# A change to a kernel

A Trainium2 kernel in raw Bass. Each change is traced through the code before it is run; then its result is given, and at the end why.

## The inputs

The reference program's inputs, by name, type and shape:

~~~text
x: float32 [6250, 128]
src: int32 [100000]
dst: int32 [100000]
L0_gnn_W: float32 [128, 128]
L0_gnn_att_src: float32 [8, 16]
L0_gnn_att_dst: float32 [8, 16]
L0_gnn_bias: float32 [128]
L0_gnn_bn_gamma: float32 [128]
L0_gnn_bn_beta: float32 [128]
L1_gnn_W: float32 [128, 128]
L1_gnn_b: float32 [128]
L1_gnn_gamma: float32 [128]
L1_gnn_beta: float32 [128]
L2_gnn_W_pre: float32 [256, 128]
L2_gnn_b_pre: float32 [128]
L2_gnn_W_post: float32 [1664, 128]
L2_gnn_b_post: float32 [128]
L2_gnn_W_lin: float32 [128, 128]
L2_gnn_b_lin: float32 [128]
L2_gnn_gamma: float32 [128]
L2_gnn_beta: float32 [128]
L3_gnn_W_l: float32 [128, 128]
L3_gnn_b_l: float32 [128]
L3_gnn_W_r: float32 [128, 128]
L3_gnn_b_r: float32 [128]
L3_gnn_att: float32 [128]
L3_gnn_bias: float32 [128]
~~~

## The kernel

This version passes the check below. Parts that the changes do not touch are left out, as marked.

~~~python
import concourse.bass as bass
from concourse import mybir
from contextlib import ExitStack
import math
F32, I32, BF16 = mybir.dt.float32, mybir.dt.int32, mybir.dt.bfloat16
ALU, ACT, AX = mybir.AluOpType, mybir.ActivationFunctionType, mybir.AxisListType
P = 128
D = 128
N = 6250
E = 100000
TILES = -(-N // P)
LAST = N - (TILES - 1) * P
CHUNKS = -(-E // P)
# ... lines 14 to 16 left out
GROUPS = -(-(CHUNKS + TILES - 1) // GROUP)
STEPS = GROUPS * GROUP
IT = -(-(STEPS + GROUP) // P)
SPAD = IT * P
SLOTS = GROUP * P
# ... lines 22 to 27 left out
SRC_ROWS = 125
SRC_COLS = E // SRC_ROWS
COUNTED = 16
# ... lines 31 to 33 left out
CH = 4
NCH = -(-TILES // CH)
PNA_PARTS = 13
def whole_program_tensors(nc, ctx):
    g = {}
    def sb(name, shape, dt):
        g[name] = ctx.enter_context(nc.sbuf_tensor(name, shape, dt))
    g["gathered"] = [ctx.enter_context(nc.semaphore(f"gathered{b}")) for b in range(4)]
# ... lines 42 to 54 left out
    sb("end_idx", [P, TILES], I32)
# ... lines 56 to 62 left out
    sb("WF", [P, PNA_PARTS, D], F32)
# ... lines 64 to 89 left out
def wait_alone(eng, sem, value, stood):
    if isinstance(value, int) and value <= 0:
        return
    eng.wait_ge(sem, value)
    if not isinstance(value, int):
        eng.sem_inc(stood, 1)
# ... lines 96 to 131 left out
def build_steps(nc, g, x, src, dst, w):
    with ExitStack() as ctx:
        def sb(name, shape, dt):
            return ctx.enter_context(nc.sbuf_tensor(name, shape, dt))
        sem = Semaphores(nc, ctx, "")
# ... lines 137 to 145 left out
        before = sb("before", [P, IT, SPAD], BF16)
# ... lines 147 to 167 left out
        part = sb("part", [SRC_ROWS, SRC_COLS], I32)
# ... lines 169 to 229 left out
        with nc.Block() as block:
            @block.gpsimd
            def _(pool):
# ... lines 233 to 248 left out
                for k in range(IT):
                    pool.indirect_dma_start(
                        out=edges[:, k, :], out_offset=None, in_=g["step_rows"][:, :],
                        in_offset=bass.IndirectOffsetOnAxis(ap=chunk_i[:, k:k + 1], axis=0)).then_inc(gathered, 16)
# ... lines 253 to 256 left out
            def _(sp):
# ... lines 258 to 263 left out
                sp.dma_start(tail[0:1, 0:TAIL], src[FULL * P:E].unsqueeze(0)).then_inc(tail_in, 16)
                sp.dma_start(tail[0:1, P:P + TAIL], dst[FULL * P:E].unsqueeze(0)).then_inc(tail_in, 16)
# ... lines 266 to 272 left out
                sp.dma_start(last_dst[FULL - whole * P:CHUNKS - whole * P, whole:whole + 1],
                             dst[E - 1:E].unsqueeze(0)).then_inc(last_in, 16)
# ... lines 275 to 282 left out
                sp.dma_start(g["keys"][0:P].unsqueeze(0), padrow[:]).then_inc(keys_out, 16)
                sp.dma_start(g["keys"][P + SPAD * P:2 * P + SPAD * P].unsqueeze(0), padrow[:]).then_inc(keys_out, 16)
# ... lines 285 to 294 left out
            def _(act):
# ... lines 296 to 301 left out
                for k in range(PNA_PARTS):
                    turned_in(k)
                    act.wait_ge(w_product, k + 1)
                    nc.scalar.copy(g["WF"][:, k, :], ps_t[:, 2, 0:D]).then_inc(w_done, 1)
# ... lines 306 to 311 left out
                nc.scalar.activation(g["b3"][:, D:D + 1], ps_t[:, 2, 1:2], ACT.Copy, scale=SLOPE).then_inc(w_done, 1)
# ... lines 313 to 316 left out
            def _(dve):
# ... lines 318 to 326 left out
                def tell_apart():
                    V.tensor_copy(iota_rep[:], ints[0:SRC_ROWS, 0:P].unsqueeze(2).to_broadcast([SRC_ROWS, P, COUNTED])).then_inc(split, 1)
                    dve.wait_ge(raw_in, 16)
                    V.tensor_single_scalar(part[:], raw[:], P - 1, op=ALU.bitwise_and).then_inc(split, 1)
                    dve.wait_ge(split, 2)
                    V.tensor_copy(lo_f[:], part[:]).then_inc(split, 1)
                    dve.wait_ge(split, 3)
                    V.tensor_single_scalar(part[:], raw[:], 7, op=ALU.logical_shift_right).then_inc(split, 1)
                    dve.wait_ge(split, 4)
                    V.tensor_copy(hi_f[:], part[:]).then_inc(split, 1)
                counts_made = [0]
                def onehot(count):
                    for i in range(counts_made[0], counts_made[0] + count):
                        cols = slice(i * COUNTED, (i + 1) * COUNTED)
# ... lines 341 to 401 left out
                V.tensor_tensor(v[:], key[:], key[:, :, 0:1].to_broadcast([P, IT, P]), ALU.is_equal).then_inc(first_step, 1)
                dve.wait_ge(first_step, 3)
                V.tensor_tensor(v[:], v[:], carried_own[:].unsqueeze(2).to_broadcast([P, IT, P]), ALU.mult).then_inc(first_step, 1)
# ... lines 405 to 412 left out
                for k in range(IT):
                    dve.wait_ge(counted, 2 + k)
                    cols = slice(k * P, (k + 1) * P)
# ... lines 416 to 423 left out
            def _(pe):
# ... lines 425 to 467 left out
                nc.tensor.matmul(ps_t[:, 2, 1:2], b_l[:].to_broadcast([D, P]), g["att"][:], start=True, stop=True).then_inc(w_product, 1)
# ... lines 469 to 483 left out
def per_feature(v, tiles=TILES):
    return v.unsqueeze(1).to_broadcast([P, tiles, v.shape[1]])
def norm_matmul(nc, g, name, H, W, NC, evacuate, loads=(), stores=(), column=None):
# ... lines 487 to 489 left out
    with ExitStack() as ctx:
        sem = Semaphores(nc, ctx, name)
# ... lines 492 to 494 left out
        if W is not None:
            HT = ctx.enter_context(nc.sbuf_tensor(name + "_ht", [P, TG, P], F32))
            TP = ctx.enter_context(nc.psum_tensor(name + "_tp", [P, 2, 2, 512], F32))
            OP = ctx.enter_context(nc.psum_tensor(name + "_op", [P, len(banks), 512], F32))
# ... lines 499 to 511 left out
        def tiles(i):
            return slice(i * TG, (i + 1) * TG)
# ... lines 514 to 603 left out
class ResidualNorm:
    def __init__(self, nc, g, ctx, name, norm, ch, products, rows_ring, residual=True):
# ... lines 606 to 608 left out
        def sb(n, shape, dt=F32):
            return ctx.enter_context(nc.sbuf_tensor(name + n, shape, dt))
        self.sem = sem = Semaphores(nc, ctx, name)
# ... lines 612 to 650 left out
    def tiles(self, j):
        return slice(j * self.ch, min((j + 1) * self.ch, TILES))
    def width(self, j):
        return min((j + 1) * self.ch, TILES) - j * self.ch
    def cols(self, j):
        return slice(j * self.ch * P, min((j + 1) * self.ch, TILES) * P)
# ... lines 657 to 665 left out
        V = self.nc.vector
# ... lines 667 to 679 left out
    def apply(self, act, j):
        act.wait_ge(self.col_ready, 1)
        cols = self.UT[:, self.cols(j)]
        self.nc.scalar.activation(cols, cols, ACT.Relu, bias=self.shf[:], scale=self.scl[:]).then_inc(self.applied, 1)
# ... lines 684 to 690 left out
    def add(self, dve, j):
        X = self.g["X"][:, self.tiles(j), :].rearrange("p t d -> p (t d)")
        dve.wait_ge(self.tb_done, j + 1)
        self.nc.vector.tensor_tensor(X, self.TB[:, j % 2, 0:self.width(j) * P], X, ALU.add).then_inc(self.x_in, 1)
    def statistics(self, dve, j):
        V = self.nc.vector
# ... lines 697 to 705 left out
    def row_root(self, pool, j):
# ... lines 707 to 710 left out
        pool.tensor_tensor(rstd, rstd, self.g["mhalf"][:, 0:self.width(j)], ALU.pow).then_inc(self.root, 1)
# ... lines 712 to 725 left out
    def add_rows(self, pool, j):
        X = self.g["X"][:, self.tiles(j), :]
        pool.wait_ge(self.h_done, j + 1)
        pool.tensor_tensor(X, X, self.H[:, j % self.R, 0:self.width(j), :], ALU.add).then_inc(self.xh_done, 1)
# ... lines 730 to 735 left out
    def turned_in(self, act, j, out=None):
# ... lines 737 to 740 left out
        self.nc.scalar.copy(out, self.TP[:, j % 2, 0:self.width(j) * P].rearrange("p (u n) -> p u n", n=P)).then_inc(self.ht_in, 1)
class Count:
    def __init__(self, eng, sem, before):
        self.eng, self.sem, self.n = eng, sem, before
# ... lines 745 to 748 left out
def gather_step(g, pool, table, out, step, gathered):
    pool.indirect_dma_start(out=out, out_offset=None, in_=table,
                            in_offset=bass.IndirectOffsetOnAxis(ap=g["src_idx"][:, step:step + 1], axis=0)).then_inc(gathered, 16)
# ... lines 752 to 754 left out
class SoftmaxParts:
    def __init__(self, nc, g, ctx, name, heads, ACC, scaled, onehot_type=F32):
# ... lines 757 to 759 left out
        def sb(n, shape, dt=F32):
            return ctx.enter_context(nc.sbuf_tensor(name + n, shape, dt))
        self.sem = sem = Semaphores(nc, ctx, name)
        self.LR = sb("LR", [P, 2, SLOTS], BF16)
        self.MS = sb("MS", [heads, 2, SLOTS], BF16)
# ... lines 765 to 785 left out
        self.masks_in = [sem(f"masks_in{b}") for b in range(2)]
        self.start = sem("start")
        self.stood = sem("stood")
# ... lines 789 to 811 left out
    def rows_in(self, sp):
        def locrow(k, c):
            sp.dma_start(self.LR[:, c, :], self.g["row_loc"][bass.ds(k * SLOTS, SLOTS)].partition_broadcast(P)).then_inc(self.locrow_in[c], 16)
        def body(k, i, b):
# ... lines 816 to 820 left out
            for t, row in ((self.MS, "row_start"), (self.ME, "row_end")):
                sp.dma_start(t[:, c, :], self.g[row][bass.ds(k * SLOTS, SLOTS)].partition_broadcast(self.heads)).then_inc(self.masks_in[c], 16)
        in_groups_of_four(sp, body)
    def prepare(self, dve):
        V = self.nc.vector
# ... lines 826 to 832 left out
        V, c = self.nc.vector, b % 2
# ... lines 834 to 837 left out
    def node_slots(self, act, k, i, b, read):
# ... lines 839 to 842 left out
        self.nc.scalar.activation(self.SQ[:], self.LR[:, c, :], ACT.Square, bias=self.g["iota_col"][:], scale=-1.0).then_inc(self.sq_done, 1)
        wait_alone(act, self.sq_done, k + 1, self.stood)
        wait_alone(act, read, k - 1, self.stood)
        self.nc.scalar.activation(self.ST[:, c, :], self.SQ[:], ACT.Relu, bias=self.g["ones"][:, 0:1], scale=-1.0).then_inc(self.st_done, 1)
    def running_maxima(self, dve, k, i, b):
        V, p = self.nc.vector, b % 2
        last, CM, drop = self.last, self.CM, self.drop
        dve.wait_ge(self.masks_in[p], 32 * (2 * i + b // 2 + 1))
        dve.wait_ge(self.scores_done, k + 1)
        V.tensor_tensor_scan(out=self.ET[:], data0=self.MS[:, p, :], data1=self.ET[:],
                             initial=last[:, 1 - p:2 - p], op0=ALU.add, op1=ALU.max).then_inc(self.maxima_step, 1)
        dve.wait_ge(self.lf_done, k + 1)
        V.tensor_scalar(self.OH[:], self.g["iota_row"][0:self.heads, :], self.LF[:, p:p + 1], None, ALU.is_equal)
        V.tensor_scalar(self.cont[:], self.MS[:, p, 0:1], -0.5, None, ALU.is_ge).then_inc(self.maxima_step, 1)
        dve.wait_ge(self.maxima_step, 3 * k + 2)
        V.tensor_tensor_scan(out=CM[:, ::-1], data0=self.ME[:, p, ::-1], data1=self.ET[:, ::-1],
                             initial=-BIG, op0=ALU.add, op1=ALU.max).then_inc(self.cm_step, 1)
        V.tensor_copy(last[:, p:p + 1], self.ET[:, SLOTS - 1:SLOTS]).then_inc(self.cm_done, 1)
# ... lines 861 to 864 left out
    def edge_nodes(self, k, b):
        self.nc.scalar.copy(self.LOC[:, b, :], self.g["loc"][:, bass.ds(k * GROUP, GROUP)]).then_inc(self.loc_in, 1)
# ... lines 867 to 877 left out
        V, h = self.nc.vector, self.heads
# ... lines 879 to 886 left out
    def accumulate(self, dve, k, tiles, between=()):
# ... lines 888 to 893 left out
        V, ACC, R, h = self.nc.vector, self.ACC, self.R, self.heads
# ... lines 895 to 897 left out
        for cols in self.scaled:
# ... lines 899 to 915 left out
    def close(self, dve):
        dve.wait_ge(self.acc_done, self.changes * GROUPS + 1)
# ... lines 918 to 921 left out
def gat_pass(nc, g, table, destination, ACC):
    heads, hd, AC = HEADS, HF, ACC.shape[2]
    WC = D + heads
    with ExitStack() as ctx:
        def sb(n, shape, dt=F32):
            return ctx.enter_context(nc.sbuf_tensor("e0_" + n, shape, dt))
        parts = SoftmaxParts(nc, g, ctx, "e0_", heads, ACC, (slice(0, D), slice(D, WC)), BF16)
        sem = parts.sem
        G = sb("G", [P, 4, GROUP, WC])
        S = sb("S", [P, 2, GROUP, P])
# ... lines 932 to 954 left out
        with nc.Block() as block:
# ... lines 956 to 962 left out
            def _(act):
# ... lines 964 to 968 left out
                def onehots(k, b):
# ... lines 970 to 978 left out
                    nc.scalar.activation(S[:, b % 2], APART[:], ACT.Relu, bias=g["ones"][:, 0:1], scale=-1.0).then_inc(s_done, 1)
# ... lines 980 to 991 left out
            def _(dve):
# ... lines 993 to 1015 left out
                def score_sums(k, i, b, part):
# ... lines 1017 to 1019 left out
                    else:
                        dve.wait_ge(summed, 3 * k + part)
# ... lines 1022 to 1098 left out
def gatv2_pass(nc, g, table, minus_xr, ACC, att):
    AC = D + 1
    HALF = GROUP // 2
    with ExitStack() as ctx:
        def sb(n, shape, dt=F32):
            return ctx.enter_context(nc.sbuf_tensor("v_" + n, shape, dt))
        sem = Semaphores(nc, ctx, "v_")
# ... lines 1106 to 1110 left out
        MS = sb("MS", [GROUP, 2, P], BF16)
# ... lines 1112 to 1115 left out
        S = sb("S", [P, 2, GROUP, P])
        RH = sb("RH", [P, GROUP, AC])
        PW = sb("PW", [P, 2 * GROUP])
        cols = sb("cols", [P, GROUP])
# ... lines 1120 to 1126 left out
        own = sb("own", [GROUP, P])
# ... lines 1128 to 1140 left out
        last_row, before = ROWS[0:1, 160:160 + GROUP], ROWS[0:GROUP, 192:193]
# ... lines 1142 to 1144 left out
        masks_in = [sem(f"masks_in{c}") for c in range(2)]
# ... lines 1146 to 1148 left out
        stood = sem("stood")
# ... lines 1150 to 1180 left out
        with nc.Block() as block:
# ... lines 1182 to 1190 left out
            def _(sp):
# ... lines 1192 to 1195 left out
                def body(k, i, b):
                    c = b % 2
                    wait(sp, st_done, k - 1)
                    sp.dma_start(LR[:, c, :], g["row_loc"][bass.ds(k * SLOTS, SLOTS)].partition_broadcast(P)).then_inc(locrow_in[c], 16)
                    wait(sp, drop_done, k - 1)
                    for t, row in ((MS, "row_start"), (ME, "row_end"), (MF, "row_first")):
                        sp.dma_start(t[:, c, :], g[row][bass.ds(k * SLOTS, SLOTS)].rearrange("(s e) -> s e", e=P)).then_inc(masks_in[c], 16)
                in_groups_of_four(sp, body)
            @block.scalar
            def _(act):
# ... lines 1206 to 1210 left out
                def node_slots(k, i, b):
# ... lines 1212 to 1215 left out
                    nc.scalar.activation(SQ[:], LR[:, c, :], ACT.Square, bias=g["iota_col"][:], scale=-1.0).then_inc(sq_done, 1)
                    wait_alone(act, sq_done, k + 1, stood)
                    wait_alone(act, nx_done, 2 * (k - 1), stood)
                    nc.scalar.activation(ST[:, c, :], SQ[:], ACT.Relu, bias=g["ones"][:, 0:1], scale=-1.0).then_inc(st_done, 1)
# ... lines 1220 to 1228 left out
                def weighted_rows(k, b):
# ... lines 1230 to 1233 left out
                    for s in range(GROUP):
                        wait_alone(act, mm_done, GROUP * (k - 1) + s + 1, stood)
                        nc.scalar.activation(RH[:, s, :], G[:, b, s, 0:AC], ACT.Copy, scale=PW[:, s:s + 1]).then_inc(rh_done, 1)
# ... lines 1237 to 1252 left out
            def _(dve):
# ... lines 1254 to 1273 left out
                def maxima_in_steps(k, i, b):
                    c = b % 2
                    dve.wait_ge(masks_in[c], 48 * (2 * i + b // 2 + 1))
# ... lines 1277 to 1295 left out
                def maxima(k, b):
# ... lines 1297 to 1299 left out
                    V.scalar_tensor_tensor(CM[:], MF[:, c, :], before, own[:], ALU.add, ALU.max).then_inc(cm_done, 1)
# ... lines 1301 to 1303 left out
                def columns_out(k, b):
                    dve.wait_ge(columns_done, k + 1)
                    V.tensor_tensor(cols[:], columns, G[:, b, :, D + 1], ALU.add).then_inc(cols_in, 1)
                def factors_of_nodes(k, b):
                    dve.wait_ge(pw_done, k + 1)
                    V.tensor_tensor(R[:, b % 2, :], PW[:, GROUP:2 * GROUP], others[:, bass.ds(k * GROUP, GROUP)], ALU.max).then_inc(r_done, 1)
# ... lines 1310 to 1346 left out
                dve.wait_ge(acc_done, PARTS + 1 + GROUP * GROUPS)
            @block.tensor
            def _(pe):
                def tiles_of(k):
                    return load_tiles(nc, mybir.EngineType.PE, g["tile_row"], k * GROUP, GROUP)
                def destinations(k, b, tiles, h):
# ... lines 1353 to 1356 left out
                    for s in range(HALF):
                        step = h * HALF + s
                        for part in range(3):
                            ins = nc.tensor.matmul(NX[:, s * P:(s + 1) * P],
                                                   XR[:, bass.ds(tiles[step], 1), part, :].rearrange("p o d -> p (o d)"),
                                                   ST[:, b % 2, step * P:(step + 1) * P], start=(part == 0), stop=(part == 2))
# ... lines 1363 to 1376 left out
                def step_scores(k):
                    wait_alone(pe, cols_in, k + 1, stood)
                    nc.tensor.transpose(scores, cols[:], g["eye"][:]).then_inc(sc_done, 1)
# ... lines 1380 to 1385 left out
                def turn_weights(k):
# ... lines 1387 to 1389 left out
                    nc.tensor.matmul(factors, fac[:].to_broadcast([GROUP, P]), g["eye"][0:GROUP, 0:GROUP], start=True, stop=True)
# ... lines 1391 to 1410 left out
                def body(k, i, b):
# ... lines 1412 to 1424 left out
                    if not (isinstance(k, int) and k >= GROUPS - 2):
# ... lines 1426 to 1430 left out
                    if not (isinstance(k, int) and k >= GROUPS - 2):
                        destinations(k + 2, b, tiles, 0)
                in_groups_of_four(pe, body)
                sums(GROUPS - 1, GROUPS - 1, range(GROUP))
        sem.clear()
        for b in range(4):
            g["rows_gathered"][b] += 16 * GROUP * (GROUPS // 4)
def sum_pass(nc, g, table, ACC):
# ... lines 1439 to 1441 left out
    with ExitStack() as ctx:
        sem = Semaphores(nc, ctx, name)
        G = ctx.enter_context(nc.sbuf_tensor(name + "G", [P, 2, GROUP, AC], F32))
        S = ctx.enter_context(nc.sbuf_tensor(name + "S", [P, 2, GROUP, P], F32))
        steps = ctx.enter_context(nc.sbuf_tensor(name + "steps", [P, SPAD], I32))
        ends = ctx.enter_context(nc.sbuf_tensor(name + "ends", [P, SPAD, 2], F32))
# ... lines 1448 to 1451 left out
        stood = sem("p_stood")
# ... lines 1453 to 1460 left out
        with nc.Block() as block:
            @block.gpsimd
            def _(pool):
                for k in range(GROUPS):
# ... lines 1465 to 1470 left out
            def _(act):
                act.wait_ge(ends_made, 2)
                def body(k, i, b):
                    wait_alone(act, mm_done, k - 1, stood)
                    nc.scalar.copy(G[:, b, :, D + 1:AC], ends[:, bass.ds(k * GROUP, GROUP), :]).then_inc(ends_in, 1)
                in_groups_of_two(act, body)
            @block.vector
            def _(dve):
                V = nc.vector
                def add(k, b):
                    tiles = load_tiles(nc, mybir.EngineType.DVE, g["tile_row"], k * GROUP, GROUP)
                    dve.wait_ge(mm_done, k + 1)
                    for s, t in enumerate(tiles):
                        dst = ACC[:, bass.ds(t, 1), :].rearrange("p o c -> p (o c)")
# ... lines 1485 to 1490 left out
                V.tensor_scalar(ends[:, :, 1], g["loc_end"][:], 0.0, g["iota_col"][:], ALU.is_ge, ALU.mult).then_inc(ends_made, 1)
                dve.wait_ge(numbered, 1)
                V.scalar_tensor_tensor(ends[:, :, 0], g["loc_end"][:], 0.0, steps[:], ALU.is_ge, ALU.mult).then_inc(ends_made, 1)
                dve.wait_ge(nodes_in, 1)
                def body(k, i, b):
                    wait(dve, mm_done, k - 1)
                    V.tensor_tensor(S[:, b], *onehot_rows(NODES, g["loc"], k), ALU.is_equal).then_inc(s_done, 1)
                    if not (isinstance(k, int) and k == 0):
                        add(k - 1, 1 - b)
                in_groups_of_two(dve, body)
                add(GROUPS - 1, 1)
                dve.wait_ge(acc_done, GROUP * GROUPS + 1)
            @block.tensor
            def _(pe):
                pe.wait_ge(start, 1)
                def body(k, i, b):
                    wait(pe, acc_done, 1 + GROUP * (k - 1) if not isinstance(k, int) or k >= 2 else 0)
# ... lines 1508 to 1516 left out
        for b in range(2):
            g["rows_gathered"][b] += 16 * GROUP * (GROUPS // 2)
def moments_pass(nc, g, table, extremes, ACC):
# ... lines 1520 to 1522 left out
    with ExitStack() as ctx:
        def sb(n, shape, dt=F32):
            return ctx.enter_context(nc.sbuf_tensor(name + n, shape, dt))
        sem = Semaphores(nc, ctx, name)
# ... lines 1527 to 1533 stand in the diff
        zero = sb("zero", [P, 2 * D])
        LOC = sb("LOC", [P, 2, GROUP])
        APART = sb("APART", [P, GROUP, P], BF16)
        GT = ctx.enter_context(nc.psum_tensor(name + "GT", [P, SLOTS], F32))
        BK = ctx.enter_context(nc.psum_tensor(name + "BK", [P, 2, 512], F32))
# ... lines 1539 to 1545 stand in the diff
        start = sem("start")
        loc_in = sem("loc_in")
        apart_done = sem("apart_done")
        gt_done = sem("gt_done")
        mn_done = sem("mn_done")
        scanned = sem("scanned")
# ... lines 1552 to 1557 left out
        with nc.Block() as block:
            @block.gpsimd
            def _(pool):
                for k in range(GROUPS):
                    wait(pool, pair_done, (k - Q + 1) * PAIRS)
                    for s in range(GROUP):
                        gather_step(g, pool, table[:, :], G[:, k % Q, s, :], k * GROUP + s, gathered[k % Q])
            @block.sync
# ... lines 1566 to 1580 stand in the diff
                sp.wait_ge(zero_stored, 16)
                for c in range(2):
                    for q in range(PAIRS):
                        sp.wait_ge(stored[c][q], 16 * (GROUPS // 2))
# ... lines 1585 to 1593 stand in the diff
                    nc.scalar.activation(SQ[:, b % 2], G[:, b], ACT.Square).then_inc(sq_done, 1)
                def back(k, i, b):
                    for q in range(PAIRS):
                        wait_alone(act, bk_done, PAIRS * k + q + 1, stood)
                        if not (isinstance(k, int) and k < 2):
                            wait_alone(act, stored[b % 2][q], 16 * (2 * i + b // 2), stood)
                        nc.scalar.copy(XB[:, b % 2, q], BK[:, q % 2, :].rearrange("p (s c) -> p s c", s=2)).then_inc(xb_done, 1)
                def onehots(k, b):
                    nc.scalar.copy(LOC[:, b % 2, :], g["loc"][:, bass.ds(k * GROUP, GROUP)]).then_inc(loc_in, 1)
                    wait_alone(act, loc_in, k + 1, stood)
                    wait_alone(act, s_done, k, stood)
                    for s in range(GROUP):
                        ins = nc.scalar.activation(APART[:, s, :], g["iota_row"][:], ACT.Square, bias=LOC[:, b % 2, s:s + 1], scale=-1.0)
# ... lines 1607 to 1609 left out
                    nc.scalar.activation(S[:, b % 2], APART[:], ACT.Relu, bias=g["ones"][:, 0:1], scale=-1.0).then_inc(s_done, 1)
                def body(k, i, b):
# ... lines 1612 to 1614 left out
                    if not (isinstance(k, int) and k >= GROUPS - 2):
# ... lines 1616 to 1620 left out
            def _(dve):
# ... lines 1622 to 1624 left out
                def add(k, tiles, pairs):
                    for q in pairs:
                        dve.wait_ge(pair_done, PAIRS * k + q + 1)
                        for s in (2 * q, 2 * q + 1):
                            dst = ACC[:, bass.ds(tiles[s], 1), :].rearrange("p o c -> p (o c)")
                            dve.wait_ge(acc_done, k * GROUP + s + 1)
                            V.tensor_tensor(dst, dst, OUT[:, q % 3, (s % 2) * 2 * D:(s % 2 + 1) * 2 * D], ALU.add).then_inc(acc_done, 1)
                V.memset(XT[:, 1, 0, SLOTS - 1:SLOTS], BIG).then_inc(start, 1)
                V.memset(XT[:, 1, 1, SLOTS - 1:SLOTS], -BIG).then_inc(start, 1)
                V.memset(zero[:], 0.0).then_inc(start, 1)
                V.memset(ACC[:], 0.0).then_inc(acc_done, 1)
                dve.wait_ge(start, 3)
                def body(k, i, b):
# ... lines 1638 to 1648 stand in the diff
                    if not is_first(k):
                        add(k - 1, tiles, range(PAIRS))
                in_groups_of_four(dve, body)
                add(GROUPS - 1, tiles_of(GROUPS - 1), range(PAIRS))
                dve.wait_ge(acc_done, GROUP * GROUPS + 1)
            @block.tensor
            def _(pe):
                def turn(k, i, b):
                    wait(pe, scanned, 2 * k)
# ... lines 1658 to 1661 left out
                def turn_back(k, c, q):
                    pe.wait_ge(scanned, 2 * k + 2)
# ... lines 1664 to 1697 left out
                sums(GROUPS - 1, Q - 1, range(PAIRS))
        sem.clear()
        for b in range(Q):
            g["rows_gathered"][b] += 16 * GROUP * (GROUPS // Q)
def gat_to_gcn(nc, g, ACC, XPA, H0):
    with ExitStack() as ctx:
        def sb(n, shape):
            return ctx.enter_context(nc.sbuf_tensor("f0_" + n, shape, F32))
        st = ResidualNorm(nc, g, ctx, "r0_", 0, CH, False, 4)
        sem = st.sem
# ... lines 1708 to 1718 left out
        with nc.Block() as block:
# ... lines 1720 to 1750 left out
            def _(pe):
                for j in range(st.n):
                    wait(pe, st.ut_in, j - 1)
                    pe.wait_ge(own_scaled, j + 1)
                    for u in range(st.width(j)):
# ... lines 1756 to 1763 left out
            def _(dve):
# ... lines 1765 to 1769 left out
                c.then(V.tensor_tensor(r[:], big, none[:].unsqueeze(2).to_broadcast(th), ALU.add))
# ... lines 1771 to 1782 left out
                def by_head(rows, weight, j, done):
                    heads = rows[:, st.tiles(j), 0:D].rearrange("p t (h f) -> p t h f", h=HEADS)
                    V.tensor_tensor(heads, heads, weight[:, st.tiles(j), :].unsqueeze(3).to_broadcast([P, st.width(j), HEADS, HF]),
# ... lines 1786 to 1794 left out
                for j in range(st.n + 3):
# ... lines 1796 to 1801 left out
                    if i >= 0:
                        dve.wait_ge(st.h_done, i + 1)
                        V.tensor_tensor(T[:, st.tiles(i), :], st.H[:, i % st.R, 0:st.width(i), :],
                                        g["rs_out"][:, st.tiles(i)].unsqueeze(2).to_broadcast([P, st.width(i), D]),
                                        ALU.mult).then_inc(st.taken, 1)
        sem.clear()
def gcn_to_pna(nc, g, ACC):
    with ExitStack() as ctx:
        def sb(n, shape, dt=F32):
            return ctx.enter_context(nc.sbuf_tensor("f1_" + n, shape, dt))
        st = ResidualNorm(nc, g, ctx, "r1_", 1, CH, True, 4)
        sem = st.sem
# ... lines 1814 to 1819 left out
        OP = ctx.enter_context(nc.psum_tensor("f1_OP", [P, 2, 2, 512], F32))
# ... lines 1821 to 1828 left out
        with nc.Block() as block:
            @block.gpsimd
            def _(pool):
                pool.wait_ge(counted, 2)
                for j in range(st.n):
                    rs = rs_in[:, st.tiles(j)]
                    pool.tensor_tensor(rs, rs, g["mhalf"][:, 0:st.width(j)], ALU.pow).then_inc(rs_root, 1)
# ... lines 1836 to 1842 left out
            def _(sp):
                tab2, own = (g[n].rearrange("(t p) d -> p t d", p=P) for n in ("tab2", "own2"))
                for j in range(st.n):
                    tl = st.tiles(j)
                    sp.wait_ge(st.ht_in, j + 1)
                    sp.dma_start(g["ht2"][:, st.cols(j)], HTF[:, tl, :].rearrange("p t n -> p (t n)")).then_inc(stored, 16)
                    sp.wait_ge(b_in, j + 1)
                    sp.dma_start(tab2[:, tl, :], B[:, tl, :]).then_inc(stored, 16)
                    sp.wait_ge(st.taken, j + 1)
                    sp.dma_start(own[:, tl, :], PD[:, tl, :]).then_inc(stored, 16)
                sp.wait_ge(stored, 16 * 3 * st.n)
            @block.scalar
            def _(act):
                for j in range(st.n + 1):
                    if j < st.n:
                        act.wait_ge(a_turned, j + 1)
                        wait(act, st.ut_turned, j - 1)
                        nc.scalar.copy(AT[:, j % 2, 0:st.width(j) * P], st.TP[:, j % 2, 0:st.width(j) * P]).then_inc(at_in, 1)
                    if j >= 1:
                        st.columns_in(act, j - 1, g["b1"][:])
                for j in range(st.n + 4):
# ... lines 1864 to 1870 left out
                    if i >= 0:
                        act.wait_ge(st.product, i + 1)
                        nc.scalar.copy(B[:, st.tiles(i), :], OP[:, i % 2, 0, 0:st.width(i) * D].rearrange("p (u d) -> p u d", d=D)).then_inc(b_in, 1)
            @block.tensor
            def _(pe):
                for j in range(st.n + 1):
                    if j < st.n:
                        pe.wait_ge(rows_scaled, j + 1)
                        wait(pe, at_in, j - 1)
                        for u in range(st.width(j)):
# ... lines 1881 to 1883 left out
                    if i >= 0:
                        pe.wait_ge(at_in, i + 1)
                        wait(pe, st.ut_in, i - 1)
                        nc.tensor.matmul(st.TB[:, i % 2, 0:st.width(i) * P], g["W1"][:], AT[:, i % 2, 0:st.width(i) * P],
                                         start=True, stop=True).then_inc(st.ut_turned, 1)
                for j in range(st.n + 3):
# ... lines 1890 to 1894 left out
                    if i >= 0:
# ... lines 1896 to 1898 left out
                        for half in range(2):
                            for u in range(st.width(i)):
                                ins = nc.tensor.matmul(OP[:, i % 2, half, u * D:(u + 1) * D], HTF[:, i * CH + u, :],
# ... lines 1902 to 1904 left out
            def _(dve):
# ... lines 1906 to 1910 left out
                V.tensor_copy(g["end_idx"][:], end_f[:]).then_inc(indexed, 1)
                for j in range(st.n + 3):
                    if j < st.n:
                        rows = ACC[:, st.tiles(j), 0:D]
                        dve.wait_ge(rs_root, j + 1)
                        V.tensor_tensor(rows, rows, rs_in[:, st.tiles(j)].unsqueeze(2).to_broadcast([P, st.width(j), D]),
# ... lines 1917 to 1920 left out
                for j in range(st.n + 4):
# ... lines 1922 to 1927 left out
                    if i >= 0:
                        dve.wait_ge(st.product, i + 1)
                        V.tensor_tensor(PD[:, st.tiles(i), :], OP[:, i % 2, 1, 0:st.width(i) * D].rearrange("p (u d) -> p u d", d=D),
                                        per_feature(g["b_pre"][:], st.width(i)), ALU.add).then_inc(st.taken, 1)
# ... lines 1932 to 1937 stand in the diff
        def sb(n, shape, dt=F32):
            return ctx.enter_context(nc.sbuf_tensor("f2_" + n, shape, dt))
# ... lines 1940 to 1948 stand in the diff
        U = sb("U", [P, URING, D])
        s1 = sb("s1", [P, TILES])
        s2 = sb("s2", [P, TILES])
        has = sb("has", [P, TILES])
        rd = sb("rd", [P, TILES])
# ... lines 1954 to 1962 stand in the diff
        squared = sem("squared")
        varied = sem("varied")
        clipped = sem("clipped")
        rooted = sem("rooted")
        lh_added = sem("lh_added")
        added = sem("added")
        p_turned = sem("p_turned")
        hp_in = sem("hp_in")
        p_product = sem("p_product")
# ... lines 1972 to 1974 left out
        u_turned = sem("u_turned")
        stored = sem("stored")
        upto = [min((j + 1) * CP, TILES) for j in range(st.n)]
        with nc.Block() as block:
# ... lines 1979 to 1990 stand in the diff
            @block.sync
            def _(sp):
# ... lines 1993 to 2004 stand in the diff
                    sp.dma_start(rows[:, st.tiles(j), :], T[:, st.tiles(j), :]).then_inc(stored, 16)
                sp.wait_ge(stored, 16 * st.n)
            @block.scalar
            def _(act):
                def square(j):
                    act.wait_ge(meaned, j + 1)
                    wait(act, varied, j - 1)
                    nc.scalar.activation(M2[:, j % 2, 0:st.width(j), :], mean[:, st.tiles(j), :], ACT.Square).then_inc(squared, 1)
                def root(j):
                    act.wait_ge(clipped, j + 1)
                    nc.scalar.activation(sq[:, st.tiles(j), :], sq[:, st.tiles(j), :], ACT.Sqrt).then_inc(rooted, 1)
                def parts_in(t):
                    act.wait_ge(p_turned, t + 1)
                    wait(act, p_product, t - 1)
                    nc.scalar.copy(HP[:, t % 2], st.TP[:, t % 2, :].rearrange("p (a n) -> p a n", a=4)).then_inc(hp_in, 1)
                def first_term(t):
                    act.wait_ge(p_product, t + 1)
                    wait(act, u_done, t - 1)
                    nc.scalar.copy(T0[:, t % 2], OP[:, t % 2, 0:D]).then_inc(t0_in, 1)
                def columns_in(j):
                    act.wait_ge(u_turned, upto[j])
                    nc.scalar.activation(st.UT[:, st.cols(j)], st.TB[:, j % 2, 0:st.width(j) * P], ACT.Identity,
# ... lines 2027 to 2032 left out
                for t in range(TILES):
                    j = t // CP
# ... lines 2035 to 2037 left out
                    if t % CP == 0 and j + 2 < st.n:
                        square(j + 2)
                    if t % CP == 1 and j >= 2:
                        columns_in(j - 2)
                    if t % CP == 2 and j + 2 < st.n:
                        root(j + 2)
                first_term(TILES - 1)
                for j in range((TILES - 2) // CP - 1, st.n):
# ... lines 2046 to 2054 left out
            def _(pe):
                def turn(t):
                    j, u = t // CP, t % CP
                    if u == 0:
                        pe.wait_ge(rooted, j + 1)
# ... lines 2060 to 2066 stand in the diff
                    j, u = t // CP, t % CP
# ... lines 2068 to 2078 stand in the diff
                    pe.wait_ge(u_done, t + 1)
                    if u == 0:
                        wait(pe, st.ut_in, j - 1)
                    nc.tensor.transpose(st.TB[:, j % 2, u * P:(u + 1) * P], U[:, t % URING], g["eye"][:]).then_inc(u_turned, 1)
# ... lines 2083 to 2089 left out
                for j in range(st.n + 3):
# ... lines 2091 to 2095 left out
                    if i >= 0:
                        pe.wait_ge(st.ht_in, i + 1)
                        wait(pe, st.taken, i - 1)
                        for u in range(st.width(i)):
                            nc.tensor.matmul(OP[:, 2 * (i % 2), u * (D + 1):(u + 1) * (D + 1)], st.HT[:, i % 2, u, :],
                                             g["W3"][:, 0:D + 1], start=True, stop=True)
                            ins = nc.tensor.matmul(OP[:, 2 * (i % 2) + 1, u * D:(u + 1) * D], st.HT[:, i % 2, u, :],
# ... lines 2103 to 2105 left out
            def _(dve):
                V = nc.vector
                def by_tile(v, j):
                    return v[:, st.tiles(j)].unsqueeze(2).to_broadcast([P, st.width(j), D])
                def moments(j):
# ... lines 2111 to 2131 stand in the diff
                    wait(dve, u_turned, t - URING + 1)
                    dve.wait_ge(second, t + 1)
                    V.scalar_tensor_tensor(U[:, t % URING], OP[:, t % 2, 2 * D:3 * D], s2[:, t:t + 1], T0[:, t % 2],
                                           ALU.mult, ALU.add).then_inc(u_done, 1)
                c = Count(dve, chain, 0)
                c.then(V.tensor_scalar(rd[:], g["cnt"][:], 1.0, None, ALU.max))
                c.then(V.tensor_scalar(has[:], g["cnt"][:], 0.0, None, ALU.is_gt))
                dve.wait_ge(logs, 1)
                c.then(V.reciprocal(rd[:], rd[:]))
                c.then(V.tensor_scalar(s1[:], s2[:], 1.0 / AVG_LOG, None, ALU.mult))
                c.then(V.reciprocal(s2[:], s1[:]))
# ... lines 2143 to 2148 stand in the diff
                        moments(j + 2)
                    if t >= 1:
# ... lines 2151 to 2156 stand in the diff
                for j in range((TILES - 3) // CP - 1, st.n):
                    st.column_stats(dve, j)
                st.column_scale(dve)
                for j in range(st.n + 4):
# ... lines 2161 to 2166 left out
                    if i >= 0:
                        w = st.width(i)
                        dve.wait_ge(st.product, i + 1)
                        V.tensor_tensor(T[:, st.tiles(i), :], OP[:, 2 * (i % 2), 0:w * (D + 1)].rearrange("p (u d) -> p u d", d=D + 1),
                                        per_feature(g["b3"][:, 0:D + 1], w), ALU.add)
                        V.scalar_tensor_tensor(XR[:, st.tiles(i), :], OP[:, 2 * (i % 2) + 1, 0:w * D].rearrange("p (u d) -> p u d", d=D), -1.0,
# ... lines 2173 to 2189 left out
def layer_pna(nc, g, XR):
    with ExitStack() as ctx:
        ACC = ctx.enter_context(nc.sbuf_tensor("ACC2", [P, TILES, 2 * D], F32))
        moments_pass(nc, g, g["tab2"], g["ends2"], ACC)
        pna_to_gatv2(nc, g, ACC, XR)
def layer_gatv2(nc, g, XR, out):
    with ExitStack() as ctx:
        sem = Semaphores(nc, ctx, "z_")
# ... lines 2198 to 2204 left out
        with nc.Block() as block:
            @block.vector
            def _(dve):
# ... lines 2208 to 2212 left out
                for j in range(NCH):
                    tl = slice(j * CH, min((j + 1) * CH, TILES))
                    for t in range(tl.start, tl.stop):
# ... lines 2216 to 2218 left out
                    V.scalar_tensor_tensor(g["X"][:, tl, :], ACC[:, tl, 1:D + 1], 0.0, g["X"][:, tl, :], ALU.max, ALU.add).then_inc(out_rows, 1)
# ... lines 2220 to 2229 left out
def gnn_kernel(nc, w, out):
    with ExitStack() as ctx:
# ... lines 2232 to 2235 left out
        with nc.sbuf_tensor("XR3n", [P, TILES, D], F32) as XR:
# ... lines 2237 to 2256 left out
~~~

## The check

Each version is built for the chip and then run in the instruction-level simulator with its race detector on. The run must end, and the outputs must be finite and agree with the reference within bounds. A version can fail by a data race, a semaphore race, a deadlock, NaN or inf, wrong values, a read of memory that it has not written, or a refusal by the build. The simulator fills memory that was never written with NaN and refuses most reads of bytes that still belong to an earlier tile.

## Change 1, to the kernel above

~~~diff
--- before.py
+++ after.py
@@ -1527,7 +1527,7 @@
         G = sb("G", [P, Q, GROUP, D])
         SQ = sb("SQ", [P, 2, GROUP, D])
         S = sb("S", [P, 2, GROUP, P])
-        MS = sb("MS", [P, 2, SLOTS], BF16)
+        MS = sb("MS", [P, 4, SLOTS], BF16)
         MN = sb("MN", [P, 2, SLOTS], BF16)
         XT = sb("XT", [P, 2, 2, SLOTS])
         XB = sb("XB", [P, 2, PAIRS, 2, 2 * D])
@@ -1539,7 +1539,7 @@
         OUT = ctx.enter_context(nc.psum_tensor(name + "OUT", [P, 3, 512], F32))
         gathered = g["gathered"]
         base = g["rows_gathered"][:]
-        masks_in = [sem(f"masks_in{b}") for b in range(2)]
+        masks_in = [sem(f"masks_in{b}") for b in range(4)]
         stored = [[sem(f"stored{c}{q}") for q in range(PAIRS)] for c in range(2)]
         zero_stored = sem("zero_stored")
         stood = sem("p_stood")
@@ -1566,15 +1566,16 @@
             def _(sp):
                 rows = extremes.rearrange("(s p) c -> p s c", p=P)
                 def masks(k, b):
-                    sp.dma_start(MS[:, b % 2, :], g["row_start"][bass.ds(k * SLOTS, SLOTS)].partition_broadcast(P)).then_inc(masks_in[b % 2], 16)
+                    sp.dma_start(MS[:, b, :], g["row_start"][bass.ds(k * SLOTS, SLOTS)].partition_broadcast(P)).then_inc(masks_in[b], 16)
                 def body(k, i, b):
+                    if not (isinstance(k, int) and k >= GROUPS - 4):
+                        sp.wait_ge(scanned, 2 * k + 2)
+                        masks(k + 4, b)
                     for q in range(PAIRS):
                         sp.wait_ge(xb_done, PAIRS * k + q + 1)
                         sp.dma_start(rows[:, bass.ds(k * GROUP + 2 * q + 1, 2), :], XB[:, b % 2, q]).then_inc(stored[b % 2][q], 16)
-                        if q == 0 and not (isinstance(k, int) and k >= GROUPS - 2):
-                            masks(k + 2, b)
-                masks(0, 0)
-                masks(1, 1)
+                for b in range(4):
+                    masks(b, b)
                 sp.wait_ge(start, 3)
                 sp.dma_start(rows[:, 0, :], zero[:]).then_inc(zero_stored, 16)
                 in_groups_of_four(sp, body)
@@ -1585,9 +1586,9 @@
             @block.scalar
             def _(act):
                 def minus_masks(k, i, b):
-                    wait_alone(act, masks_in[b % 2], 16 * (2 * i + b // 2 + 1), stood)
+                    wait_alone(act, masks_in[b], 16 * (i + 1), stood)
                     wait_alone(act, scanned, 2 * k - 3, stood)
-                    nc.scalar.activation(MN[:, b % 2], MS[:, b % 2, :], ACT.Copy, scale=-1.0).then_inc(mn_done, 1)
+                    nc.scalar.activation(MN[:, b % 2], MS[:, b, :], ACT.Copy, scale=-1.0).then_inc(mn_done, 1)
                 def squares(k, i, b):
                     wait_alone(act, gathered[b], base[b] + 16 * GROUP * (i + 1), stood)
                     wait_alone(act, pair_done, PAIRS * (k - 1), stood)
@@ -1638,11 +1639,11 @@
                     c = b % 2
                     if not is_first(k):
                         tiles = tiles_of(k - 1)
-                    dve.wait_ge(masks_in[c], 16 * (2 * i + b // 2 + 1))
+                    dve.wait_ge(masks_in[b], 16 * (i + 1))
                     dve.wait_ge(gt_done, k + 1)
                     dve.wait_ge(mn_done, k + 1)
                     wait(dve, bk_done, PAIRS * (k - 1))
-                    for m, (mask, op) in enumerate(((MN[:, c], ALU.min), (MS[:, c, :], ALU.max))):
+                    for m, (mask, op) in enumerate(((MN[:, c], ALU.min), (MS[:, b, :], ALU.max))):
                         wait(dve, scanned, 2 * k)
                         V.tensor_tensor_scan(out=XT[:, c, m, :], data0=mask, data1=GT[:],
                                              initial=XT[:, 1 - c, m, SLOTS - 1:SLOTS], op0=ALU.add, op1=op).then_inc(scanned, 1)
@@ -1932,6 +1933,7 @@
         sem.clear()
 def pna_to_gatv2(nc, g, ACC, XR):
     CP = 3
+    RING = 5
     PARTS = 13
     URING = 3
     with ExitStack() as ctx:
@@ -1940,9 +1942,9 @@
         st = ResidualNorm(nc, g, ctx, "r2_", 2, CP, True, 3, residual=False)
         sem = st.sem
         mean, sq, T = ACC[:, :, 0:D], ACC[:, :, D:2 * D], ACC[:, :, 0:D + 1]
-        OWN = sb("OWN", [P, 3, CP, D])
-        HR = sb("HR", [P, 3, CP * P])
-        LH = sb("LH", [P, 2, CP, 2, D])
+        OWN = sb("OWN", [P, RING, CP, D])
+        HR = sb("HR", [P, RING, CP * P])
+        LH = sb("LH", [P, RING, CP, 2, D])
         M2 = sb("M2", [P, 2, CP, D])
         HP = sb("HP", [P, 2, 4, P])
         T0 = sb("T0", [P, 2, D])
@@ -1954,9 +1956,9 @@
         OP = ctx.enter_context(nc.psum_tensor("f2_OP", [P, 4, 512], F32))
         chain = sem("chain")
         logs = sem("logs")
-        own_in = [sem(f"own_in{b}") for b in range(3)]
-        hr_in = [sem(f"hr_in{b}") for b in range(3)]
-        lh_in = [sem(f"lh_in{b}") for b in range(2)]
+        own_in = [sem(f"own_in{b}") for b in range(RING)]
+        hr_in = [sem(f"hr_in{b}") for b in range(RING)]
+        lh_in = [sem(f"lh_in{b}") for b in range(RING)]
         meaned = sem("meaned")
         scaled = sem("scaled2")
         owned = sem("owned")
@@ -1979,12 +1981,12 @@
             @block.gpsimd
             def _(pool):
                 for j in range(st.n):
-                    if j >= 2:
-                        pool.wait_ge(p_turned, upto[j - 2])
+                    if j >= RING:
+                        pool.wait_ge(p_turned, upto[j - RING])
                     for u in range(st.width(j)):
                         t = j * CP + u
-                        pool.indirect_dma_start(out=LH[:, j % 2, u].rearrange("p m d -> p (m d)"), out_offset=None, in_=g["ends2"][:, :],
-                                                in_offset=bass.IndirectOffsetOnAxis(ap=g["end_idx"][:, t:t + 1], axis=0)).then_inc(lh_in[j % 2], 16)
+                        pool.indirect_dma_start(out=LH[:, j % RING, u].rearrange("p m d -> p (m d)"), out_offset=None, in_=g["ends2"][:, :],
+                                                in_offset=bass.IndirectOffsetOnAxis(ap=g["end_idx"][:, t:t + 1], axis=0)).then_inc(lh_in[j % RING], 16)
                 st.column_root(pool)
                 for j in range(st.n):
                     st.row_root(pool, j)
@@ -1993,12 +1995,12 @@
                 own = g["own2"].rearrange("(t p) d -> p t d", p=P)
                 for j in range(st.n):
                     w = st.width(j)
-                    if j >= 3:
-                        sp.wait_ge(added, j - 2)
-                        sp.wait_ge(lh_added, j - 2)
-                        sp.wait_ge(p_product, upto[j - 3])
-                    sp.dma_start(OWN[:, j % 3, 0:w, :], own[:, st.tiles(j), :]).then_inc(own_in[j % 3], 16)
-                    sp.dma_start(HR[:, j % 3, 0:w * P], g["ht2"][:, st.cols(j)]).then_inc(hr_in[j % 3], 16)
+                    if j >= RING:
+                        sp.wait_ge(added, j - RING + 1)
+                        sp.wait_ge(lh_added, j - RING + 1)
+                        sp.wait_ge(p_product, upto[j - RING])
+                    sp.dma_start(OWN[:, j % RING, 0:w, :], own[:, st.tiles(j), :]).then_inc(own_in[j % RING], 16)
+                    sp.dma_start(HR[:, j % RING, 0:w * P], g["ht2"][:, st.cols(j)]).then_inc(hr_in[j % RING], 16)
                 rows = g["tab3"].rearrange("(t p) d -> p t d", p=P)
                 for j in range(st.n):
                     sp.wait_ge(st.taken, j + 1)
@@ -2060,7 +2062,7 @@
                         pe.wait_ge(lh_added, j + 1)
                         pe.wait_ge(added, j + 1)
                     wait(pe, hp_in, t - 1)
-                    for a, part in enumerate((mean[:, t, :], LH[:, j % 2, u, 0, :], LH[:, j % 2, u, 1, :], sq[:, t, :])):
+                    for a, part in enumerate((mean[:, t, :], LH[:, j % RING, u, 0, :], LH[:, j % RING, u, 1, :], sq[:, t, :])):
                         ins = nc.tensor.transpose(st.TP[:, t % 2, a * P:(a + 1) * P], part, g["eye"][:])
                     ins.then_inc(p_turned, 1)
                 def multiply(t):
@@ -2068,11 +2070,11 @@
                     pe.wait_ge(hp_in, t + 1)
                     wait(pe, u_done, t - 1)
                     if u == 0:
-                        pe.wait_ge(hr_in[j % 3], 16 * (j // 3 + 1))
+                        pe.wait_ge(hr_in[j % RING], 16 * (j // RING + 1))
                     for a in range(4):
                         nc.tensor.matmul(OP[:, t % 2, 0:3 * D].rearrange("p (r d) -> p r d", r=3), HP[:, t % 2, a, :],
                                          g["WF"][:, 1 + a:PARTS:4, :], start=(a == 0), stop=False)
-                    nc.tensor.matmul(OP[:, t % 2, 0:D], HR[:, j % 3, u * P:(u + 1) * P], g["WF"][:, 0, :],
+                    nc.tensor.matmul(OP[:, t % 2, 0:D], HR[:, j % RING, u * P:(u + 1) * P], g["WF"][:, 0, :],
                                      start=False, stop=True).then_inc(p_product, 1)
                 def turn_out(t):
                     j, u = t // CP, t % CP
@@ -2111,21 +2113,24 @@
                     tl, w = st.tiles(j), st.width(j)
                     V.tensor_tensor(mean[:, tl, :], mean[:, tl, :], by_tile(rd, j), ALU.mult).then_inc(meaned, 1)
                     V.tensor_tensor(sq[:, tl, :], sq[:, tl, :], by_tile(rd, j), ALU.mult).then_inc(scaled, 1)
-                    own = OWN[:, j % 3, 0:w, :]
-                    dve.wait_ge(own_in[j % 3], 16 * (j // 3 + 1))
+                    own = OWN[:, j % RING, 0:w, :]
+                    dve.wait_ge(own_in[j % RING], 16 * (j // RING + 1))
                     V.tensor_tensor(own, own, by_tile(has, j), ALU.mult).then_inc(owned, 1)
-                    ends = LH[:, j % 2, 0:w]
-                    dve.wait_ge(lh_in[j % 2], 16 * sum(st.width(i) for i in range(j % 2, j + 1, 2)))
-                    dve.wait_ge(owned, j + 1)
-                    V.tensor_tensor(ends, ends, own.unsqueeze(2).to_broadcast([P, w, 2, D]), ALU.add).then_inc(lh_added, 1)
                 def deviations(j):
                     tl, w = st.tiles(j), st.width(j)
                     dve.wait_ge(squared, j + 1)
                     dve.wait_ge(scaled, j + 1)
                     V.tensor_tensor(sq[:, tl, :], sq[:, tl, :], M2[:, j % 2, 0:w, :], ALU.subtract).then_inc(varied, 1)
-                    V.tensor_tensor(mean[:, tl, :], mean[:, tl, :], OWN[:, j % 3, 0:w, :], ALU.add).then_inc(added, 1)
+                    dve.wait_ge(owned, j + 1)
+                    V.tensor_tensor(mean[:, tl, :], mean[:, tl, :], OWN[:, j % RING, 0:w, :], ALU.add).then_inc(added, 1)
                     dve.wait_ge(varied, j + 1)
                     V.tensor_scalar(sq[:, tl, :], sq[:, tl, :], 0.0, STD_EPS, ALU.max, ALU.add).then_inc(clipped, 1)
+                def ends_of_runs(j):
+                    w = st.width(j)
+                    ends = LH[:, j % RING, 0:w]
+                    dve.wait_ge(lh_in[j % RING], 16 * sum(st.width(i) for i in range(j % RING, j + 1, RING)))
+                    dve.wait_ge(owned, j + 1)
+                    V.tensor_tensor(ends, ends, OWN[:, j % RING, 0:w, :].unsqueeze(2).to_broadcast([P, w, 2, D]), ALU.add).then_inc(lh_added, 1)
                 def other_terms(t):
                     dve.wait_ge(t0_in, t + 1)
                     V.scalar_tensor_tensor(T0[:, t % 2], OP[:, t % 2, D:2 * D], s1[:, t:t + 1], T0[:, t % 2], ALU.mult, ALU.add).then_inc(second, 1)
@@ -2143,6 +2148,7 @@
                 for j in range(2):
                     moments(j)
                     deviations(j)
+                    ends_of_runs(j)
                 for t in range(TILES):
                     j = t // CP
                     if t % CP == 0 and j + 2 < st.n:
@@ -2151,6 +2157,7 @@
                         other_terms(t - 1)
                     if t % CP == 1 and j + 2 < st.n:
                         deviations(j + 2)
+                        ends_of_runs(j + 2)
                     if t % CP == 2 and j >= 2:
                         st.column_stats(dve, j - 2)
                 other_terms(TILES - 1)
~~~

### Trace

1. Hunks in order.
- moments_pass: `MS` grows from 2 to 4 slots of `SLOTS` BF16.
- `masks_in` grows from 2 to 4 semaphores.
- sync: `masks` indexes slot and semaphore by `b`. The refill becomes `masks(k + 4, b)` behind `scanned`, ahead of the stores, and four loads are primed.
- scalar: `minus_masks` reads `MS[:, b, :]` and waits for `16 * (i + 1)`.
- vector: the same slot and count for the max scan.
- pna_to_gatv2: `RING = 5`. `OWN` and `HR` go 3→5 and `LH` 2→5; `own_in`, `hr_in` and `lh_in` follow.
- gpsimd and sync: refill guards become `j - RING`.
- tensor: ring indices in `turn` and `multiply`.
- vector: the `LH` add leaves `moments` for a new `ends_of_runs`. `deviations` gains a wait on `owned`, and there are two new call sites.

2. Mask counts. Group k is 4i + b; the old count `2 * i + b // 2 + 1` equals k//2 + 1, which agrees. Slot b receives groups b, b+4, b+8, and so on, each adding 16. Group 0 waits for masks_in[0] ≥ 16, group 5 (i=1, b=1) for masks_in[1] ≥ 32, and group 42 (i=10, b=2) for masks_in[2] ≥ 176, which is eleven loads: 2, 6, ..., 42. The counts match.

3. Can `masks(k + 4, b)` overwrite a mask still being read? The readers of slot b for group k are the scalar copy into `MN` and the max scan. The refill follows `sp.wait_ge(scanned, 2 * k + 2)`. Each group adds two to `scanned`, and the max scan is the second, so 2k+2 means it has finished. Before the scans the vector queue waited for `mn_done` ≥ k+1, and that increment sits on the scalar copy itself. Both readers are therefore complete. For k=0 the refill of slot 0 follows scanned=2. `scanned` has no other increment in the printed lines, and `wait(dve, scanned, 2 * k)` before each scan keeps the scans of group k behind those of group k-1.

4. Semaphore race on `masks_in[b]`? Two mask loads must not be in flight on one `masks_in[b]`, whose waits count load by load: the Trainium skill's DMA page warns that early engine increments of the second can fill the first's count. Load k+4 is issued only after scanned 2k+2, hence after both waits for load k. Only one load per semaphore is open. The four primed loads use four separate semaphores.

5. Last trips. With GROUP = 8 (left out, but consistent with PSUM: GT 2 banks, BK 2, OUT 3, and with 832 steps) GROUPS is 104. The guard skips refills only when k is an integer ≥ GROUPS-4. The helper's body is left out. Its name and `GROUPS // 4` show a body of four positions, and the old guard at GROUPS-2 already needed the final trip as integers. The final trip is exactly 100..103, so the last refill comes at k=99 and loads 103, whose rows exist. Every load is consumed by a scan wait before the block ends.

6. Deadlock through the earlier wait on sync? Stores for group k wait for `xb_done`, which follows `bk_done`, and `turn_back` itself waits for `scanned, 2 * k + 2`. The new wait is already implied by what follows it. Scan k needs bk_done up to 4(k-1), so groups up to k-2 must be turned back. The copies that this needs wait for stores from groups k-4 and before, which sync issued before reaching body k-1. Masks for k were issued at k-4 or primed. No cycle arises.

7. Does the scalar call pass b below 4? Lines 1612–1614 are left out. The printed `squares(k, i, b)` uses `gathered[b]` and `G[:, b]`, so the body's b runs 0..3. The `minus_masks` call is not visible; nothing printed shows a shifted b.

8. `LH` in pna. TILES=49 and CP=3 give n=17 and a last width of 1. Gathers for j=0..4 go to five slots with no guard. For j=5 the pool waits for p_turned ≥ upto[0]=3. Transposes of tiles 0..2 are the last readers of slot 0, and `turn` waited for lh_added ≥ 1 first, so the in-place add is complete too. For j=16, slot 1, the guard is upto[11]=36, correct for tiles 33..35. Count for j=5: `16 * sum` over i=0,5 is 96, which is six gathers. For j=16: i=1,6,11,16 gives 16·(3+3+3+1)=160. The next gather on a semaphore waits until the group's transposes are done, after the vector wait on it, so no foreign increment can meet it.

9. `OWN` and `HR`. Load j=5 waits for added ≥ 1, lh_added ≥ 1 and p_product ≥ 3. `OWN` slot 0 is read by the multiply in place, the mean add and the ends add. The first is ordered by `owned`; the others carry the two awaited counts. `HR` slot 0 is read by the matmuls of tiles 0..2, covered by upto[0]. At j=16 the guards are added ≥ 12, lh_added ≥ 12 and p_product ≥ 36, all for j=11. Waits of 16·(j//5+1) give 16 for j=4, 32 for j=5 and 64 for j=16 (1, 6, 11, 16).

10. The split of `moments`. The removed block held `lh_in`, `owned` and the ends add. Does the mean add now read an unfinished `OWN`? `deviations` has `dve.wait_ge(owned, j + 1)` immediately before it, which is needed because the skill's Vector page says a queue's own order does not make read-after-write safe. The ends add has the same wait. Mean add and ends add both only read `OWN`. `squared` still precedes the change of `mean`. The broadcast operand is [P, w, 1, D] to [P, w, 2, D], the same shape as before. Both inputs and the output are in SBUF from partition 0.

11. Is any `ends_of_runs(j)` missing or too late? j=0 and 1 run before the tile loop. t=3j+1 calls j+2, so j=2 comes at t=1 and j=16 at t=43 (j=14). `deviations` has the same condition. All 17 `lh_added` increments occur, in order.

12. Deadlock in pna. At t=3j the vector queue waits for own_in of j+2, whose load needs counts for j-3. Its p_product need is upto[j-3]=3j-6, already required by earlier `other_terms`. At t=3j+1 `lh_in` of j+2 needs p_turned 3j-6, also past. `other_terms(3j)` stands before it and needs tile 3j, whose `turn` needs lh_added ≥ j+1; that add ran at t=3(j-2)+1. Even if the tensor queue turns one tile ahead, at 3j+3, lh_added j+2 was made at t=3j-2. Progress holds. The final gather is issued before `st.column_root(pool)`, whose results are needed only after the tile loop.

13. Reuse of addresses. The first five unguarded loads may land where moments_pass had buffers. Its gathers, mask loads and stores are awaited before its block ends, so nothing printed is outstanding.

14. Space. `MS` adds 4096 bytes. `OWN` adds 3072, `HR` 3072 and `LH` 9216, together 15360 bytes. The skill leaves about 212992 bytes per partition. Of the tensors live in moments_pass, ACC2 50176, X and XR3n 50176, WF 6656, G 16384, SQ 8192, S 8192, MS 8192, MN 4096, XT 16384, XB 16384, zero 1024, LOC 64 and APART 2048 come to 187968 bytes. Most of the other shared tensors are left out, so the total cannot be formed. About 25000 bytes remain for them; index and location rows of 3584 bytes each and small weights could fit. In the pna pass ResidualNorm's own sizes are left out as well. This stays an open risk. Nine more semaphores in separate passes are small against the 256 on the core, of which some are reserved.

15. Weighing. No ordering, count or index fault was found. The riskiest new access is the refill `MS[:, b, :]` for k+4, closed by `sp.wait_ge(scanned, 2 * k + 2)` together with the vector wait on `mn_done`. The moved `OWN` read is closed by `dve.wait_ge(owned, j + 1)`. The residual doubt is SBUF space, then the unseen call of `minus_masks`. The forecast is that the version passes.

Verdict before the run: it passes the check (chance of passing: 84 in 100).

### Result

The version passed the check. It also gave the right result on a Trainium2 chip.

## Why change 1 passed

A near version failed with a data race:

~~~text
RaceCondition: Single-core race (core 0)
READ(f2_OWN) without proper synchronization with prior op WRITE(f2_OWN) which is DVE instruction #5811, but this READ is only synchronized with DVE instructions through #5810.
Prior Instruction I-21002 : DVE TensorTensor wait:S[r2_own_in0]>=16 out=[dt.float32@f2_OWN_set:[[1920, 128], [1, 384]]] in=[dt.float32@f2_OWN_set:[[1920, 128], [1, 384]], dt.float32@f2_has_set:[[49, 128], [1, 3], [0, 128]]] op=AluOpType.mult  update:S[r2_owned]++1
[cut]
~~~

From that version to this one:

~~~diff
--- before.py
+++ after.py
@@ -2122,4 +2122,5 @@
                     dve.wait_ge(scaled, j + 1)
                     V.tensor_tensor(sq[:, tl, :], sq[:, tl, :], M2[:, j % 2, 0:w, :], ALU.subtract).then_inc(varied, 1)
+                    dve.wait_ge(owned, j + 1)
                     V.tensor_tensor(mean[:, tl, :], mean[:, tl, :], OWN[:, j % RING, 0:w, :], ALU.add).then_inc(added, 1)
                     dve.wait_ge(varied, j + 1)
~~~

The change could most easily have broken where `moments` was split. In the kernel before it, `dve.wait_ge(owned, j + 1)` stood in `moments` ahead of the ends add, so it also covered the later read of `OWN` in `deviations`. The change moves that block into `ends_of_runs`, which is called after `deviations`. The mean add would then read `OWN` with no wait on the multiply that wrote it. The line added before that add, `dve.wait_ge(owned, j + 1)`, keeps it right.

The near version differs only by lacking that line. Its message names the writer: the multiply into `f2_OWN` that waits for `r2_own_in0` ≥ 16 and increments `r2_owned`, so slot 0 at j=0. The reader was synchronized through #5810 while the writer is #5811. #5810 is likely the `sq` multiply, whose `scaled` count `deviations` awaits. The reader is cut from the message and is likely the mean add.

The rule comes from the message: on the Vector engine a read must be synchronized with the write even when both are on that one engine. The Vector page agrees that the DRAIN does not make a same-engine read-after-write safe, but it also reports that one intervening DVE op removed the stale read, and the `sq` subtract stands between these two. Whether the near version would go wrong on the chip is not run.

The `MS` refill is held by `sp.wait_ge(scanned, 2 * k + 2)`, with `mn_done` awaited before the scans.

The trace in hindsight. The forecast was right. Step 10 decided it: it asked whether the mean add reads an unfinished `OWN` and closed it with `dve.wait_ge(owned, j + 1)`, the exact line the near version lacks. The ring counts recount: 160 for `lh_in` at j=16, 64 for `own_in`, 36 for `upto[11]`, and 187968 bytes for the listed tensors. Step 5 took `GROUP` = 8 and the integer last trip by inference, step 7 rested on the unprinted `minus_masks` call, and step 14 could not form the space total. The pass settles the space doubt, and the simulator and chip results show no fault from the other two.

To carry over. When a block holding a semaphore wait is moved behind another reader on the same Vector queue, check which later reads that wait also covered, and that each still stands behind a wait or an explicit drain that covers the write.
